# A change to a kernel

A Trainium2 kernel in Tile. Each change is traced through the code before it is run; then its result is given, and at the end why.

## The inputs

From the reference program:

~~~python
kernel_name = 'mk_hybrid_d1_jaxref_r8_c8e238'
~~~

The reference program's inputs, by name, type and shape:

~~~text
L0_attn_a_x: float32 [4, 512, 256]
L0_attn_a_W_Q: float32 [16, 256, 128]
L0_attn_a_W_K: float32 [16, 256, 128]
L0_attn_a_W_V: float32 [16, 256, 128]
L0_attn_a_W_O: float32 [16, 128, 256]
L0_attn_a_b_Q: float32 [16, 128]
L0_attn_a_b_K: float32 [16, 128]
L0_attn_a_b_V: float32 [16, 128]
L0_attn_a_b_O: float32 [256]
L0_attn_b_Wqa: float32 [256, 64]
L0_attn_b_Wqb: float32 [64, 3072]
L0_attn_b_Wkva: float32 [256, 128]
L0_attn_b_Wkvb: float32 [64, 4096]
L0_attn_b_Wout: float32 [2048, 256]
L0_ffn_conv_w: float32 [256, 2]
L0_ffn_Wq: float32 [256, 128]
L0_ffn_Wk: float32 [256, 128]
L0_ffn_Wv: float32 [256, 256]
L0_ffn_Wg: float32 [256, 256]
L0_ffn_router_w: float32 [16, 16, 2]
L0_ffn_Wout: float32 [256, 256]
~~~

## The kernel

This version passes the check below. Parts that the changes do not touch are left out, as marked.

~~~python
# ... lines 1 to 3 stand in the diff
import concourse.bass as bass
import concourse.tile as tile
from concourse import mybir
from concourse._compat import with_exitstack
from concourse.masks import make_causal_mask, make_identity
F32 = mybir.dt.float32
I32 = mybir.dt.int32
AF = mybir.ActivationFunctionType
ALU = mybir.AluOpType
# ... lines 13 to 15 left out
P = 128
B, S, D = 4, 512, 256
NT = S // P
DC = D // P
H = 16
DH = 128
RANK = 64
NOPE, ROPE, VDIM = 128, 64, 128
QHEAD = NOPE + ROPE
HDK, HDV = 8, 16
DK, DV = 128, 256
NIN = 2 * DK + 2 * DV + H
EPS = 1e-5
MASK = -1e30
@with_exitstack
def network(ctx: ExitStack, tc: tile.TileContext, ins: dict, out: bass.AP):
    nc = tc.nc
    const = ctx.enter_context(tc.tile_pool(name="const", bufs=1))
    xpool = ctx.enter_context(tc.tile_pool(name="x", bufs=1))
    xtpool = ctx.enter_context(tc.tile_pool(name="xT", bufs=4))
    lnpool = ctx.enter_context(tc.tile_pool(name="ln", bufs=2))
    gpool = ctx.enter_context(tc.tile_pool(name="g", bufs=1))
# ... lines 38 to 40 left out
    dram = ctx.enter_context(tc.tile_pool(name="dram", bufs=1, space=DRAM))
# ... lines 42 to 44 left out
    def ps_tp():
        return psum.tile([P, 512], F32, tag="tp", name="ps_tp", bufs=2)
# ... lines 47 to 56 left out
    for i in range(2):
        slots.update({f"wq{i}": S, f"wk{i}": S, f"wv{i}": 2 * S, f"wo{i}": 2 * S})
        slots.update({f"qT{i}": S, f"kT{i}": S, f"v{i}": 4 * S, f"probs{i}": 4 * S})
        slots.update({f"squares{i}": 5 * D, f"turned{i}": 5 * D})
    for i in range(4):
        slots[f"zT{i}"] = 2 * S
    def slot(tag, name, cols=None):
        return wpool.tile([P, slots[tag]], F32, tag=tag, name=name)[:, : cols or slots[tag]]
    def load_x(b):
        for t in range(NT):
# ... lines 67 to 72 left out
    minus_half = const.tile([P, 8], F32, name="minus_half")
    nc.gpsimd.memset(minus_half, -0.5)
    def new_xT():
        return xtpool.tile([P, DC, S], F32, tag="xT", name="xT")
    def run(job):
        for _ in job:
            pass
    class Lane:
        def __init__(self):
            self.jobs = []
        def add(self, *jobs):
            self.jobs.extend(jobs)
        def step(self):
            while self.jobs:
                try:
                    return next(self.jobs[0])
                except StopIteration:
                    self.jobs.pop(0)
    norms, work = Lane(), Lane()
    last_lane = [work]
    def beside(times=1):
        for _ in range(times):
# ... lines 95 to 116 stand in the diff
                xn, x[b][t], AF.Identity, bias=shift[:, t : t + 1], scale=rstd[:, t : t + 1]
            )
            return xn
        def transpose(t, xn):
            pt = ps_tp()
            for c in range(DC):
# ... lines 123 to 129 stand in the diff
            yield
            for i in range(2):
                transpose(t + i, normed[i])
            yield
        take(xT)
    Q = 32
    NQ = P // Q
    NB = NT * (NT + 1) // 2
    first_block = [k * NT - k * (k - 1) // 2 for k in range(NT)]
    def attention_full(events, prologue, prologue_end):
        HG = 4
        units = [(b, h) for b in range(B) for h in range(H)]
        n = len(units)
        wq, wk, wv, wo = {}, {}, {}, {}
        def load_pair(p, w):
            h = 2 * p % H
            name = "wq" if w is wq else "wk"
            w[p] = slot(f"{name}{p % 2}", name).rearrange("p (c n) -> p c n", c=DC)
            nc.sync.dma_start(w[p], ins["a_" + name][:, :, h * DH : (h + 2) * DH])
        def load_values(g):
            h = HG * g % H
            wv[g] = slot(f"wv{g % 2}", "wv").rearrange("p (c n) -> p c n", c=DC)
            nc.sync.dma_start(wv[g], ins["a_wv"][:, :, h * DH : (h + HG) * DH])
        def load_output(g):
            h = HG * g % H
            wo[g] = slot(f"wo{g % 2}", "wo").rearrange("p (h n) -> p h n", h=HG)
            nc.sync.dma_start(wo[g], ins["a_wo"][:, h : h + HG, :])
        load_values(0)
        load_pair(0, wq)
# ... lines 159 to 161 left out
        load_pair(1, wq)
        load_values(1)
        bo = slot("bo", "bo")
# ... lines 165 to 172 left out
        def keep(b):
            def take(xT):
                xTs[b] = xT
            return take
        def take_bias(b):
            def take():
# ... lines 179 to 183 left out
        values, queries, keys, probs, squares, turned, zTs = {}, {}, {}, {}, {}, {}, {}
# ... lines 185 to 198 left out
        def project(u, w):
            b, h = units[u]
            ps = ps_mm()
            for c in range(DC):
                nc.tensor.matmul(
                    ps,
                    lhsT=w[u // 2][:, c, (u % 2) * DH : (u % 2 + 1) * DH],
                    rhs=xTs[b][:, c, :],
                    start=(c == 0),
                    stop=(c == DC - 1),
                )
            if w is wq:
                queries[u] = slot(f"qT{u % 2}", "qT")
                nc.scalar.activation(
                    queries[u], ps, AF.Identity, bias=bq[:, h : h + 1], scale=scale
                )
            else:
                keys[u] = slot(f"kT{u % 2}", "kT")
                nc.vector.tensor_scalar(keys[u], ps, bias[:, 1, h : h + 1], None, ALU.add)
        def score(u, t):
            if t == 0:
                pr = slot(f"probs{u % 2}", "probs").rearrange("p (t k) -> p t k", t=NT)
                nmax = small.tile([P, 4], F32, tag="nmax", name="nmax")
                total = small.tile([P, 4], F32, tag="total", name="total")
                probs[u] = pr, nmax, total
            pr, nmax, total = probs[u]
            m = (t + 1) * P
            ps = ps_sc()
            nc.tensor.matmul(
                ps[:, :m],
                lhsT=queries[u][:, t * P : (t + 1) * P],
                rhs=keys[u][:, :m],
                start=True,
                stop=True,
            )
            nc.vector.tensor_tensor_reduce(
                ps[:, :m], ps[:, :m], mask[:, S - m :], -1.0, 3.0e38, ALU.add, ALU.min, nmax[:, t : t + 1]
            )
            nc.scalar.activation(
                pr[:, t, :m],
                ps[:, :m],
                AF.Exp,
                bias=nmax[:, t : t + 1],
                scale=-1.0,
                accum_out=total[:, t : t + 1],
            )
        def divide(u):
            pr, _, total = probs[u]
# ... lines 247 to 253 left out
        def turn(u, k):
            if k == 0:
                squares[u] = slot(f"squares{u % 2}", "squares")
            f, m = first_block[k], NT - k
            nc.vector.transpose(
                squares[u].rearrange("p (j n b) -> p n j b", j=NQ, b=Q)[:, f : f + m],
                probs[u][0][:, k:, k * P : (k + 1) * P].rearrange("p t (j b) -> p t j b", b=Q),
            )
        def carry(u):
# ... lines 263 to 266 left out
            rows = way.rearrange("(i q) (j n) -> j q i n", i=NQ, j=NQ)
# ... lines 268 to 271 left out
        def mix(u):
# ... lines 273 to 286 left out
            if u % 2 == 0:
                pair = slot(f"zT{u // 2 % 4}", "zT").rearrange(
# ... lines 289 to 294 left out
        def output(g, t):
            b = HG * g // H
            po = ps_mm()
            for i in range(HG):
                nc.tensor.matmul(
                    po[:, :D],
                    lhsT=zTs[HG * g + i][:, t].rearrange("p i b -> p (i b)"),
                    rhs=wo[g][:, i, :],
                    start=(i == 0),
                    stop=(i == HG - 1),
                )
            nc.vector.tensor_tensor(x[b][t], x[b][t], po[:, :D], ALU.add)
        groups = n // HG
        def load(i):
# ... lines 309 to 311 left out
            pair = (i + 3) // 2
# ... lines 313 to 371 left out
    HT = NT // 2
    gslots = dict(w0=HT * DV, w1=HT * DV, cx=DC * HT * P, q=HT * DK, gd=HT * (DV + H))
    gslots.update({f"kv{l}": HT * (DK + DV) for l in range(B)})
    def wide(tag, half, name=None, cols=None):
        tile_ = gpool.tile([P, gslots[tag]], F32, tag=f"{tag}_{half}", name=name or tag)
        return tile_[:, : cols or gslots[tag]]
    def gated_weights():
# ... lines 379 to 394 left out
        nc.gpsimd.affine_select(
            per_head, per_head, [[-P, DC], [HDV, H]], ALU.is_ge, 0.0, base=HDV - 1, channel_multiplier=-1
# ... lines 397 to 399 left out
        diff = gpool.tile([P, DC], F32, name="diff")
        nc.vector.tensor_tensor(diff, rw[:, :, 0], rw[:, :, 1], ALU.subtract)
        for c in range(DC):
            nc.vector.tensor_scalar(
                per_head[:, c, :], per_head[:, c, :], diff[:, c : c + 1], None, ALU.mult
# ... lines 405 to 424 left out
        yield
        mean = gpool.tile([P, DC, H], F32, name="mean")
        for c in range(DC):
            by_head = w_in[:, c, 2 * DK : 2 * DK + DV].rearrange("p (h d) -> p h d", d=HDV)
            nc.vector.tensor_reduce(mean[:, c, :], by_head, AX.X, ALU.add)
            nc.vector.tensor_scalar(mean[:, c, :], mean[:, c, :], 1.0 / HDV, None, ALU.mult)
            nc.vector.tensor_tensor(
                by_head, by_head, mean[:, c, :].unsqueeze(2).to_broadcast([P, H, HDV]), ALU.subtract
# ... lines 433 to 444 stand in the diff
            )
        yield
        if l:
            for c in range(DC):
                nc.vector.scalar_tensor_tensor(
# ... lines 450 to 464 stand in the diff
                    nc.tensor.matmul(
                        ps[:, : hi - lo],
                        lhsT=cx[:, c, i * P : (i + 1) * P],
                        rhs=w_in[:, c, lo:hi],
                        start=(c == 0),
                        stop=(c == DC - 1),
                    )
                if lo:
                    nc.scalar.copy(gd[:, i, :], ps[:, : DV + H])
                else:
                    nc.scalar.copy(q[:, i, :], ps[:, :DK])
                    nc.scalar.copy(kv[:, i, :], ps[:, DK:])
                yield
        gate, dl = gd[:, :, :DV], gd[:, :, DV:]
# ... lines 479 to 492 stand in the diff
                nc.gpsimd.tensor_tensor(tmp[dst], a_, b_, ALU.mult)
                if dst == 1:
                    yield
            yield
            nc.gpsimd.tensor_tensor(lo, tmp[0], tmp[1], ALU.subtract)
# ... lines 498 to 527 stand in the diff
            nc.vector.tensor_copy(count, e[:, 0])
        nc.vector.reciprocal(count, count)
        nc.vector.tensor_scalar(gap, gap, 1.0, HDK**-0.5 / 4, ALU.add, ALU.mult)
        nc.vector.tensor_tensor(gap, gap, count, ALU.mult)
        turn_q = rotate(q) if l else iter(())
        next(turn_q, None)
        yield
        nc.vector.scalar_tensor_tensor(gate, thg, 1.0, gate, ALU.add, ALU.mult)
# ... lines 536 to 564 stand in the diff
        if l:
            weigh(nc.gpsimd, part[1], 1)
        yield
        if l > 1:
            weigh(nc.gpsimd, part[2], 2)
        if l:
            nc.vector.tensor_tensor(o, o, part[1], ALU.add)
            yield
        if l > 2:
            weigh(nc.vector, part[1], 3)
            yield
        for m in range(2, l + 1):
# ... lines 577 to 591 stand in the diff
        )
        nc.gpsimd.tensor_tensor(o, o, gate, ALU.mult)
        yield
        for _ in range(3):
            nc.vector.tensor_tensor(square, root, root, ALU.mult)
# ... lines 597 to 607 stand in the diff
                )
        nc.scalar.copy(oT.rearrange("p t n -> p (t n)"), pt)
        yield
        for i, t in enumerate(tiles):
            po = ps_mm()
            for c in range(DC):
                nc.tensor.matmul(
                    po[:, :D],
                    lhsT=oT[:, i, c * P : (c + 1) * P],
# ... lines 617 to 620 left out
            nc.vector.tensor_tensor(x[l][t], x[l][t], po[:, :D], ALU.add)
            if after:
                after(l, t)
            yield
    def in_turn(*jobs):
        jobs = list(jobs)
        while jobs:
            for job in list(jobs):
                try:
                    next(job)
                    yield
                except StopIteration:
                    jobs.remove(job)
    OCT = H // 8
    lower, upper = slice(0, RANK), slice(RANK, P)
    tables = dram.tile([P, 3 * S], F32, name="tables")
    to_queries = dram.tile([P, OCT * S], F32, name="to_queries")
    to_output = [dram.tile([P, 4 * D], F32, name=f"to_output{o}") for o in range(OCT)]
    def lowrank_weights():
        cos, sin = wide("kv0", 0, "cos", S), wide("kv0", 1, "sin", S)
        wkv_flat = wide("kv1", 0, "wkv", S)
        wkv = wkv_flat.rearrange("p (c a i r) -> p c a i r", c=DC, a=2, i=2)
        pe = ins["b_wqpe"].rearrange("r i (o s p) d -> r i o s p d", s=2, p=4)
        wqT, wkT, wvT, queries, wq = [], [], [], [], []
# ... lines 645 to 653 left out
        places = [("kv1", 1), ("kv2", 0), ("kv2", 1), ("kv3", 0), ("kv3", 1), ("q", 0)]
        for i, place in enumerate(places):
            h0, h1 = 3 * i, min(H, 3 * i + 3)
            part = wide(*place, "wout", (h1 - h0) * D).rearrange("p (h d) -> p h d", d=D)
# ... lines 658 to 660 left out
        for i in range(2):
            nc.sync.dma_start(wkv[:, :, 0, i, :], ins["b_wkva"][:, :, :RANK])
            for block in range(2):
                for odd in range(2):
                    to = block * 32 + odd * 16
                    at = odd * 32 + block * 16
                    rows = slice(i * RANK + to, i * RANK + to + 16)
# ... lines 668 to 675 left out
        for o in range(OCT):
            for i in range(2):
                for block in range(2):
                    for odd in range(2):
                        to = block * 32 + odd * 16
                        at = odd * 32 + block * 16
# ... lines 682 to 694 left out
            nc.scalar.copy(wq[o][lower], ps[lower, :].rearrange("r (s p k) -> r p s k", s=2, p=4))
            yield
        for i, part in enumerate((cos, sin, wkv_flat)):
            nc.sync.dma_start(tables[:, i * S : (i + 1) * S], part)
        yield
        for o in range(OCT):
            nc.sync.dma_start(to_queries[:, o * S : (o + 1) * S], queries[o])
        yield
        outs = []
        for q in range(H // 4):
            outs.append(wide(f"w{q // 2}", q % 2, "wvo"))
            ps = ps_mm()
            for j in range(2):
                for i, half in enumerate((lower, upper)):
                    h = 4 * q + 2 * i + j
                    nc.tensor.matmul(
                        ps[half, j * D : (j + 1) * D],
# ... lines 712 to 716 left out
            nc.scalar.copy(outs[q], ps)
            yield
        for q in range(H // 4):
            nc.sync.dma_start(to_output[q // 2][:, q % 2 * S : (q % 2 + 1) * S], outs[q])
        yield
    def attention_lowrank(xTs, events):
        scale = 1.0 / math.sqrt(QHEAD)
        partner = [(i + 16) % 32 for i in range(32)]
# ... lines 725 to 744 stand in the diff
            lw["wkv"] = wkv.rearrange("p (c a i r) -> p c a i r", c=DC, a=2, i=2)
        def load_last():
            lw["wvo"] = []
            for o in range(OCT):
                part = slot(f"wo{o}", "wvo")
                nc.sync.dma_start(part, to_output[o])
                lw["wvo"].append(part.rearrange("p (i d) -> p i d", i=4))
        def buffers():
            mask = lw["mask"] = slot("mask", "mask_b")
            nc.gpsimd.memset(mask[:, : S - 32], 0.0)
            for h in range(4):
                nc.gpsimd.tensor_copy(mask[h * 32 : (h + 1) * 32, S - 32 :], causal[:32, :32])
            lw["probs"] = {}
            lw["probsT"] = {}
        def split(tag, k):
            flat = slot(tag, f"probsT{k}")
            lw["probsT"][k] = flat[:, : 2 * S].rearrange("p (b q) -> p b q", b=2)
            return flat[:, 2 * S :]
        def probs_of(t, parts):
            m = (t + 1) * P
            lw["probs"][t] = [part[:, i : i + m] for part in parts for i in range(0, part.shape[-1], m)]
            for i in range(3):
                nc.gpsimd.memset(lw["probs"][t][i][:, t * P + (i + 1) * 32 :], 0.0)
# ... lines 768 to 775 stand in the diff
            nc.scalar.copy(first[lower], rank[lower])
            nc.scalar.copy(second[upper], rank[upper])
            def rest():
                nc.vector.stream_shuffle(t2, t2, partner)
                nc.gpsimd.tensor_tensor(second[lower], t1[lower], t2[lower], ALU.add)
                nc.gpsimd.tensor_tensor(first[upper], t1[upper], t2[upper], ALU.add)
            return rest
        def compress_queries(b):
            qas[b] = slot("wk0", "qa")
            ps = ps_mm()
            for c in range(DC):
                nc.tensor.matmul(
                    ps,
                    lhsT=lw["wqa"][:, c].rearrange("p i r -> p (i r)"),
                    rhs=xTs[b][:, c, :],
                    start=(c == 0),
                    stop=(c == DC - 1),
                )
            nc.scalar.activation(qas[b], ps, AF.Copy, scale=scale)
        def compress_keys(b):
            pk = [ps_mm() for _ in range(2)]
            for i in range(2):
                for c in range(DC):
                    nc.tensor.matmul(
                        pk[i],
                        lhsT=lw["wkv"][:, c, i].rearrange("p i r -> p (i r)"),
# ... lines 802 to 805 left out
            keys[b] = [slot(f"{tag}{b % 2}", f"kTb{s}") for s, tag in enumerate(("qT", "kT"))]
            rotated(*(k.rearrange("p (i q) -> p i q", q=32) for k in keys[b]), pk)()
        def compress_values(b):
            vals[b] = rests[b % 2].rearrange("p (t r) -> p t r", t=NT)
            pc = ps_mm()
            for t in range(NT):
                for c in range(DC):
                    nc.tensor.matmul(
                        pc[:, t * RANK : (t + 1) * RANK],
                        lhsT=xTs[b][:, c, t * P : (t + 1) * P],
                        rhs=lw["wkv"][:, c, 0, 0, :],
                        start=(c == 0),
                        stop=(c == DC - 1),
                    )
            nc.vector.tensor_copy(vals[b], pc[:, : NT * RANK].rearrange("p (t r) -> p t r", r=RANK))
        def project(b, o, p):
# ... lines 822 to 828 stand in the diff
                nc.tensor.matmul(
                    ps,
                    lhsT=lw["wq"][half, o, p].rearrange("r s k -> r (s k)"),
                    rhs=qas[b][half, :],
                    start=True,
                    stop=True,
                )
            q = queries[b, o]
            return rotated(q[0][:, :, p, :], q[1][:, :, p, :], pq)
        sums, rests = {}, {}
        def score(u, i):
            b, o, s, t = units[u]
            q, kT, probs = queries[b, o][s], keys[b][s], lw["probs"][t]
            if i == 0:
                nmax = small.tile([P, 4], F32, tag="nmax", name="nmax")
                total = small.tile([P, 4], F32, tag="total", name="total")
                sums[u] = nmax, total
            nmax, total = sums[u]
            m = t * P + (i + 1) * 32
            ps = ps_sc()[:, :m]
            nc.tensor.matmul(
                ps,
                lhsT=q[:, m // 32 - 1].rearrange("p h q -> p (h q)"),
                rhs=kT[:, :m],
                start=True,
                stop=True,
            )
            nc.vector.tensor_tensor_reduce(
                ps, ps, lw["mask"][:, S - m :], -1.0, 3.0e38, ALU.add, ALU.min, nmax[:, i : i + 1]
            )
            nc.scalar.activation(
                probs[i][:, :m],
                ps,
                AF.Exp,
                bias=nmax[:, i : i + 1],
                scale=-1.0,
                accum_out=total[:, i : i + 1],
            )
        def divide(u):
            t = units[u][3]
            probs = lw["probs"][t]
            inv = small.tile([P, 4], F32, tag="inv", name="inv")
            nc.vector.reciprocal(inv, sums.pop(u)[1])
            for i in range(4):
                m = t * P + (i + 1) * 32
                nc.gpsimd.tensor_scalar(
                    probs[i][:, :m], probs[i][:, :m], inv[:, i : i + 1], 1.0, ALU.mult, ALU.mult
                )
        def turn(u, k):
            t = units[u][3]
            pt = ps_tp()
            for i in range(4):
                nc.tensor.transpose(
                    pt.rearrange("p (h i q) -> p h i q", h=4, i=4)[:, :, i, :],
                    lw["probs"][t][i][:, k * P : (k + 1) * P],
                    ident,
                )
            to = lw["probsT"][k][:, t % 2, :]
            if k == 1 and t > 1:
# ... lines 888 to 894 stand in the diff
            if k == 0:
                open_bank.append(ps_pz())
            pz = open_bank[-1]
            first = 0 if k < t else 1
            for i in range(2):
                nc.tensor.matmul(
                    pz[i * RANK : (i + 1) * RANK, first * 256 :],
                    lhsT=vals[b][:, k, :],
                    rhs=lw["probsT"][k][:, first:, i * 256 : (i + 1) * 256],
                    start=(k == 0),
# ... lines 905 to 923 stand in the diff
                )
            nc.vector.tensor_tensor(x[b][t], x[b][t], po[:, :D], ALU.add)
        def prologue(i):
# ... lines 927 to 992 stand in the diff
    def keep_lowrank(b):
        def take(xT):
            lowrank_in[b] = xT
        return take
    def finished(layer, l):
        complete.add((layer, l))
        if layer == 0 and l > 1:
            norms.add(norm(l, keep_lowrank(l)))
        return
        yield
    def then_gated(layer, l, after=None):
# ... lines 1004 to 1014 stand in the diff
        if b and b < B and h == 6:
            norms.add(norm(b - 1, then_gated(0, b - 1)))
        if (b, h) == (B - 1, 0):
            assert (0, 0) in complete
            norms.add(norm(0, keep_lowrank(0)))
    def during_lowrank(u, b, jb):
        if u == 0:
            assert (0, 1) in complete
# ... lines 1023 to 1038 stand in the diff
    j = np.arange(ROPE // 2, dtype=f)
    theta = f(10000.0) ** (f(-2.0) * j / f(ROPE))
    ang = (np.arange(S, dtype=f)[None, :] * theta[:, None].astype(f)).astype(f)
    c, s = np.cos(ang).astype(f), np.sin(ang).astype(f)
    cos = np.concatenate([np.ones((RANK, S), f), c, c])
    sin = np.concatenate([np.zeros((RANK, S), f), -s, s])
    inv = f(1.0) / f(10000.0) ** (np.arange(0, HDK, 2, dtype=f) / f(HDK))
    ang = (np.arange(1, B, dtype=f)[:, None] * inv[None, :].astype(f)).astype(f)
    rot = np.stack([np.cos(ang), np.sin(ang)]).astype(f)
    return {"c_cos": cos, "c_sin": sin, "c_rot": rot}
def _layout(inp):
    def rows(w):
# ... lines 1051 to 1053 left out
    def heads(w):
        return w.transpose(1, 0, 2).reshape(D, H * DH)
    wqb = a("L0_attn_b_Wqb").reshape(RANK, H, QHEAD)
# ... lines 1057 to 1061 left out
    qpe = wqb[:, :, NOPE:]
    wv = a("L0_ffn_Wv")
    laid = {
        "x": a("L0_attn_a_x"),
        "a_wq": rows(heads(a("L0_attn_a_W_Q"))),
        "a_wk": rows(heads(a("L0_attn_a_W_K"))),
        "a_wv": rows(heads(a("L0_attn_a_W_V"))),
# ... lines 1069 to 1071 left out
        "b_wqa": rows(a("L0_attn_b_Wqa")),
        "b_wkva": rows(np.concatenate([wkva[:, :RANK], pe[:, straight], pe[:, swapped]], axis=1)),
# ... lines 1074 to 1102 left out
~~~

## The check

Each version is built for the chip and then run in the instruction-level simulator with its race detector on. The run must end, and the outputs must be finite and agree with the reference within bounds. A version can fail by a data race, a semaphore race, a deadlock, NaN or inf, wrong values, a read of memory that it has not written, or a refusal by the build. The simulator fills memory that was never written with NaN and refuses most reads of bytes that still belong to an earlier tile. Tile gives a tile its slot at its first write; tiles of one tag take their slots in the order in which the code first writes them, while other ready work may be reordered; a deadlock over slots is found when the kernel is built.

## Change 1, to the kernel above

~~~diff
--- before.py
+++ after.py
@@ -1,3 +1,4 @@
+import itertools
 import math
 from contextlib import ExitStack
 import numpy as np
@@ -95,22 +96,23 @@
             lanes = [norms, work] if last_lane[0] is work else [work, norms]
             last_lane[0] = lanes[0] if lanes[0].jobs else lanes[1]
             last_lane[0].step()
-    def norm(b, take, extra=None):
+    def norm(b, take, extra=None, tiles=range(NT), xT=None):
         stats = lnpool.tile([P, NT, 6], F32, name="stats")
         mv = lnpool.tile([P, NT, 2], F32, name="mv")
-        for t in range(NT):
+        for t in tiles:
             nc.vector.bn_stats(stats[:, t, :], x[b][t])
             nc.vector.bn_aggr(mv[:, t, :], stats[:, t, :])
             yield
         rstd = lnpool.tile([P, NT], F32, name="rstd")
-        nc.gpsimd.tensor_scalar(rstd, mv[:, :, 1], EPS, None, ALU.add)
-        nc.gpsimd.tensor_tensor(rstd, rstd, minus_half[:, :NT], ALU.pow)
         shift = lnpool.tile([P, NT], F32, name="shift")
-        nc.gpsimd.tensor_tensor(shift, mv[:, :, 0], rstd, ALU.mult)
-        nc.gpsimd.tensor_scalar(shift, shift, -1.0, 1.0, ALU.mult, ALU.mult)
-        yield
-        yield
-        xT = new_xT()
+        some = slice(tiles[0], tiles[-1] + 1)
+        nc.gpsimd.tensor_scalar(rstd[:, some], mv[:, some, 1], EPS, None, ALU.add)
+        nc.gpsimd.tensor_tensor(rstd[:, some], rstd[:, some], minus_half[:, some], ALU.pow)
+        nc.gpsimd.tensor_tensor(shift[:, some], mv[:, some, 0], rstd[:, some], ALU.mult)
+        nc.gpsimd.tensor_scalar(shift[:, some], shift[:, some], -1.0, 1.0, ALU.mult, ALU.mult)
+        yield
+        yield
+        xT = xT or new_xT()
         def normalise(t):
             xn = lnpool.tile([P, D], F32, name="xn")
             nc.scalar.activation(
@@ -123,7 +125,7 @@
                 nc.tensor.transpose(pt[:, c * P : (c + 1) * P], xn[:, c * P : (c + 1) * P], ident)
             copy = nc.scalar.copy if t % 2 else nc.vector.tensor_copy
             copy(xT[:, :, t * P : (t + 1) * P], pt[:, : DC * P].rearrange("p (c s) -> p c s", c=DC))
-        for t in range(0, NT, 2):
+        for t in tiles[::2]:
             normed = [normalise(t), normalise(t + 1)]
             if extra and t + 2 == NT:
                 extra()
@@ -433,12 +435,16 @@
             )
             yield
     history = {}
-    def gated(layer, l, xT, xT_before, half, after):
-        tiles = range(half * HT, (half + 1) * HT)
-        rows = slice(half * HT * P, (half + 1) * HT * P)
+    def gated(layer, l, xT, xT_before, tiles, half, after):
+        nt, place = len(tiles), tiles[0] // HT
+        rows = slice(tiles[0] * P, (tiles[-1] + 1) * P)
+        first = tiles[0] % HT
+        def past(m):
+            kv, r = history[layer, m, place]
+            return kv[:, first : first + nt, :], r[:, first * H : (first + nt) * H]
         def little(name, cols, tag=None):
-            return gpool.tile([P, cols], F32, tag=f"{tag or name}_{half}", name=name)
-        cx = wide("cx", half).rearrange("p (c s) -> p c s", c=DC)
+            return gpool.tile([P, HT * H], F32, tag=f"{tag or name}_{half}", name=name)[:, :cols]
+        cx = wide("cx", half, "cx", DC * nt * P).rearrange("p (c s) -> p c s", c=DC)
         for c in range(DC):
             nc.gpsimd.tensor_scalar(
                 cx[:, c, :], xT[:, c, rows], conv[:, c, 1:2], 1.0, ALU.mult, ALU.mult
@@ -450,15 +456,15 @@
                     cx[:, c, :], xT_before[:, c, rows], conv[:, c, 0:1], cx[:, c, :], ALU.mult, ALU.add
                 )
             yield
-        th = wide("w0", half, "th").rearrange("p (c s) -> p c s", c=DC)
+        th = wide("w0", half, "th", DC * nt * P).rearrange("p (c s) -> p c s", c=DC)
         nc.scalar.activation(th, cx, AF.Tanh, scale=0.5)
         yield
         nc.vector.scalar_tensor_tensor(cx, th, 1.0, cx, ALU.add, ALU.mult)
         yield
-        q = wide("q", half).rearrange("p (t k) -> p t k", t=HT)
-        kv = wide(f"kv{l}", half, "kv").rearrange("p (t k) -> p t k", t=HT)
-        gd = wide("gd", half).rearrange("p (t k) -> p t k", t=HT)
-        for i in range(HT):
+        q = wide("q", half, "q", nt * DK).rearrange("p (t k) -> p t k", t=nt)
+        kv = wide(f"kv{l}", half, "kv", nt * (DK + DV)).rearrange("p (t k) -> p t k", t=nt)
+        gd = wide("gd", half, "gd", nt * (DV + H)).rearrange("p (t k) -> p t k", t=nt)
+        for i in range(nt):
             for lo, hi in ((0, 512), (512, NIN)):
                 ps = ps_mm()
                 for c in range(DC):
@@ -479,14 +485,14 @@
         turn_tmp = wide("cx", half, "turn")
         def rotate(a):
             qk = a.rearrange("p t (a f j) -> p t a f j", f=2, j=HDK // 2)
-            part = [P, HT, H, HDK // 2]
+            part = [P, nt, H, HDK // 2]
             lo, hi = qk[:, :, :, 0, :], qk[:, :, :, 1, :]
             cos, sin = (
                 rot[:, i, l - 1, :].unsqueeze(1).unsqueeze(1).to_broadcast(part) for i in range(2)
             )
-            size = HT * H * HDK // 2
+            size = nt * H * HDK // 2
             tmp = [
-                turn_tmp[:, i * size : (i + 1) * size].rearrange("p (t a j) -> p t a j", t=HT, a=H)
+                turn_tmp[:, i * size : (i + 1) * size].rearrange("p (t a j) -> p t a j", t=nt, a=H)
                 for i in range(4)
             ]
             for dst, a_, b_ in ((0, lo, cos), (1, hi, sin), (2, hi, cos), (3, lo, sin)):
@@ -498,30 +504,31 @@
             nc.gpsimd.tensor_tensor(hi, tmp[2], tmp[3], ALU.add)
             yield
         turn_k = rotate(kv[:, :, :DK]) if l else iter(())
-        thq = wide("w0", half, "thq", HT * DK).rearrange("p (t k) -> p t k", t=HT)
-        thg = wide("w1", half, "thg").rearrange("p (t v) -> p t v", t=HT)
+        thq = wide("w0", half, "thq", nt * DK).rearrange("p (t k) -> p t k", t=nt)
+        thg = wide("w1", half, "thg", nt * DV).rearrange("p (t v) -> p t v", t=nt)
         nc.scalar.activation(thq, q, AF.Tanh, scale=0.5)
-        r = little("r", HT * H, f"r{l}")
-        by_tile = [r[:, i * H : (i + 1) * H] for i in range(HT)]
-        nc.vector.tensor_scalar(r.rearrange("p (t h) -> p t h", t=HT), dl, -(2.0**-25), None, ALU.is_ge)
-        history[layer, l, half] = kv, r
-        gap = little("gap", HT * H)
+        r = little("r", nt * H, f"r{l}")
+        by_tile = [r[:, i * H : (i + 1) * H] for i in range(nt)]
+        nc.vector.tensor_scalar(r.rearrange("p (t h) -> p t h", t=nt), dl, -(2.0**-25), None, ALU.is_ge)
+        if nt == HT:
+            history[layer, l, place] = kv, r
+        gap = little("gap", nt * H)
         nc.vector.scalar_tensor_tensor(
-            gap.rearrange("p (t h) -> p t h", t=HT), dl, -1.0, dl, ALU.mult, ALU.max
+            gap.rearrange("p (t h) -> p t h", t=nt), dl, -1.0, dl, ALU.mult, ALU.max
         )
         next(turn_k, None)
         yield
         nc.scalar.activation(thg, gate, AF.Tanh, scale=0.5)
-        e = gpool.tile([P, B, HT * H], F32, tag=f"e_{half}", name="e")
+        e = gpool.tile([P, B, HT * H], F32, tag=f"e_{half}", name="e")[:, :, : nt * H]
         for m in range(l + 1):
-            nc.vector.tensor_tensor(e[:, m], r, history[layer, m, half][1], ALU.is_equal)
+            nc.vector.tensor_tensor(e[:, m], r, r if m == l else past(m)[1], ALU.is_equal)
         next(turn_k, None)
         yield
         nc.vector.scalar_tensor_tensor(q, thq, 1.0, q, ALU.add, ALU.mult)
         nc.scalar.activation(gap, gap, AF.Tanh, scale=0.5)
         next(turn_k, None)
         yield
-        count = little("count", HT * H)
+        count = little("count", nt * H)
         if l:
             nc.vector.tensor_reduce(count, e[:, : l + 1].rearrange("p m h -> p h m"), AX.X, ALU.add)
         else:
@@ -536,29 +543,29 @@
         next(turn_q, None)
         yield
         nc.vector.tensor_tensor(
-            e[:, : l + 1], e[:, : l + 1], gap.unsqueeze(1).to_broadcast([P, l + 1, HT * H]), ALU.mult
+            e[:, : l + 1], e[:, : l + 1], gap.unsqueeze(1).to_broadcast([P, l + 1, nt * H]), ALU.mult
         )
         next(turn_q, None)
         yield
-        a = gpool.tile([P, B, HT * H], F32, tag=f"a_{half}", name="a")
-        prod = wide("w0", half, "prod").rearrange("p (i t k) -> p i t k", i=2, t=HT)
+        a = gpool.tile([P, B, HT * H], F32, tag=f"a_{half}", name="a")[:, :, : nt * H]
+        prod = wide("w0", half, "prod", 2 * nt * DK).rearrange("p (i t k) -> p i t k", i=2, t=nt)
         for m in range(l + 1):
-            nc.vector.tensor_tensor(prod[:, m % 2], q, history[layer, m, half][0][:, :, :DK], ALU.mult)
+            nc.vector.tensor_tensor(prod[:, m % 2], q, (kv if m == l else past(m)[0])[:, :, :DK], ALU.mult)
             nc.vector.tensor_reduce(
                 a[:, m], prod[:, m % 2].rearrange("p t (h d) -> p (t h) d", d=HDK), AX.X, ALU.add
             )
             yield
         nc.vector.tensor_tensor(a[:, : l + 1], a[:, : l + 1], e[:, : l + 1], ALU.mult)
         yield
-        o = wide("cx", half, "o").rearrange("p (t v) -> p t v", t=HT)
+        o = wide("cx", half, "o", nt * DV).rearrange("p (t v) -> p t v", t=nt)
         part = [o] + [
-            wide(f"w{i}", half, "part").rearrange("p (t v) -> p t v", t=HT) for i in range(min(l, 2))
+            wide(f"w{i}", half, "part", nt * DV).rearrange("p (t v) -> p t v", t=nt) for i in range(min(l, 2))
         ]
         def weigh(engine, to, m):
             engine.tensor_tensor(
                 to.rearrange("p t (h d) -> p t h d", d=HDV),
-                history[layer, m, half][0][:, :, DK:].rearrange("p t (h d) -> p t h d", d=HDV),
-                a[:, m].rearrange("p (t h) -> p t h", t=HT).unsqueeze(3).to_broadcast([P, HT, H, HDV]),
+                (kv if m == l else past(m)[0])[:, :, DK:].rearrange("p t (h d) -> p t h d", d=HDV),
+                a[:, m].rearrange("p (t h) -> p t h", t=nt).unsqueeze(3).to_broadcast([P, nt, H, HDV]),
                 ALU.mult,
             )
         weigh(nc.vector, o, 0)
@@ -577,15 +584,15 @@
             nc.vector.tensor_tensor(o, o, part[(m - 1) % 2 + 1], ALU.add)
             yield
         og = o.rearrange("p t (h d) -> p (t h) d", d=HDV)
-        sq = wide("w0", half, "sq").rearrange("p (n d) -> p n d", d=HDV)
+        sq = wide("w0", half, "sq", nt * DV).rearrange("p (n d) -> p n d", d=HDV)
         nc.scalar.activation(sq, og, AF.Square)
         yield
-        var = little("var", HT * H)
+        var = little("var", nt * H)
         nc.vector.tensor_reduce(var, sq, AX.X, ALU.add)
         nc.vector.tensor_scalar(var, var, 1.0 / HDV, EPS, ALU.mult, ALU.add)
         yield
-        half_var, root = little("half_var", HT * H, "gap"), little("root", HT * H)
-        square = little("square", HT * H, "count")
+        half_var, root = little("half_var", nt * H, "gap"), little("root", nt * H)
+        square = little("square", nt * H, "count")
         nc.vector.tensor_scalar(half_var, var, -0.5, None, ALU.mult)
         nc.vector.tensor_scalar(
             root.bitcast(I32), var.bitcast(I32), -0.5, float(0x5F3759DF), ALU.mult, ALU.add
@@ -597,11 +604,11 @@
             nc.vector.tensor_tensor(square, square, half_var, ALU.mult)
             nc.vector.scalar_tensor_tensor(root, square, 1.5, root, ALU.add, ALU.mult)
             yield
-        nc.vector.tensor_tensor(og, og, root.unsqueeze(2).to_broadcast([P, HT * H, HDV]), ALU.mult)
-        yield
-        oT = wide("w1", half, "oT").rearrange("p (t n) -> p t n", t=HT)
-        pt = ps_tp()
-        for i in range(HT):
+        nc.vector.tensor_tensor(og, og, root.unsqueeze(2).to_broadcast([P, nt * H, HDV]), ALU.mult)
+        yield
+        oT = wide("w1", half, "oT", nt * DV).rearrange("p (t n) -> p t n", t=nt)
+        pt = ps_tp()[:, : nt * DC * P]
+        for i in range(nt):
             for c in range(DC):
                 nc.tensor.transpose(
                     pt[:, (i * DC + c) * P : (i * DC + c + 1) * P], o[:, i, c * P : (c + 1) * P], ident
@@ -725,20 +732,23 @@
         lw, qas, keys, vals, queries = {}, {}, {}, {}, {}
         octets = [(b, o) for b in range(B) for o in range(OCT)]
         units = [(b, o, s, t) for b, o in octets for s in range(2) for t in range(NT)]
+        units.sort(key=lambda unit: (unit[0], unit[0] == B - 1 and unit[3] // 2))
         n, per_batch = len(units), OCT * 8
         def load_first():
             wqa = slot("bo", "wqa").rearrange("p (c i r) -> p c i r", c=DC, i=2)
             for i in range(2):
                 nc.sync.dma_start(wqa[:, :, i, :], ins["b_wqa"])
             lw["wqa"] = wqa
-        def load_tables():
-            angles, wq = slot("wv1", "angles"), slot("wv0", "wqb")
+        def load_queries():
+            wq = slot("wv0", "wqb")
+            nc.sync.dma_start(wq, to_queries)
+            lw["wq"] = wq.rearrange("r (o p s k) -> r o p s k", o=OCT, p=4, s=2)
+        def load_angles():
+            angles = slot("wv1", "angles")
             nc.sync.dma_start(angles, tables[:, : 2 * S])
-            nc.sync.dma_start(wq, to_queries)
             lw["cos"], lw["sin"] = (
                 angles[:, i * S : (i + 1) * S].rearrange("p (i q) -> p i q", q=32) for i in range(2)
             )
-            lw["wq"] = wq.rearrange("r (o p s k) -> r o p s k", o=OCT, p=4, s=2)
         def load_keys():
             wkv = slot("wq1", "wkv")
             nc.sync.dma_start(wkv, tables[:, 2 * S :])
@@ -768,8 +778,8 @@
         def rotated(first, second, ps):
             rank, straight = (p.rearrange("p (i q) -> p i q", q=32) for p in ps)
             t1, t2 = (
-                slot(tag, "turns").rearrange("p (i q) -> p i q", q=32)
-                for tag in ("wq0", "wk1")
+                slot(tag, "turns", S).rearrange("p (i q) -> p i q", q=32)
+                for tag in ("wq0", lw["turn"])
             )
             nc.vector.tensor_tensor(t1, straight, lw["cos"], ALU.mult)
             nc.vector.tensor_tensor(t2, straight, lw["sin"], ALU.mult)
@@ -822,7 +832,7 @@
             if p == 0:
                 queries[b, o] = [
                     slot(tag, f"qTb{s}").rearrange("p (i h q) -> p i h q", h=4, q=32)
-                    for s, tag in enumerate((("probs0", "queries")[o % 2], f"v{o % 2}"))
+                    for s, tag in enumerate((("queries", "probs0")[o % 2], f"v{o % 2}"))
                 ]
             pq = [ps_mm() for _ in range(2)]
             for ps, half in zip(pq, (lower, upper)):
@@ -888,7 +898,7 @@
                 nc.vector.tensor_copy(to, pt)
             else:
                 nc.scalar.copy(to, pt)
-        quads = {}
+        quads, turns = {}, itertools.count()
         open_bank = []
         def values(u, k):
             b, o, s, t = units[u]
@@ -905,19 +915,17 @@
                     stop=(k == t),
                 )
             if k == t:
-                if t == 1:
-                    quads[b, o, s] = slot(f"zT{1 + u // NT % 3}", "zTb").rearrange(
-                        "p (t n) -> p t n", t=NT
+                if s == 0:
+                    quads[b, o, t // 2] = slot(f"zT{1 + next(turns) % 3}", "zTb").rearrange(
+                        "p (s n) -> p s n", s=2
                     )
-                nc.vector.tensor_copy(
-                    quads[b, o, s][:, t - 1 : t + 1, :].rearrange("p b n -> p (b n)"), open_bank.pop()
-                )
+                nc.vector.tensor_copy(quads[b, o, t // 2][:, s, :], open_bank.pop())
         def output(b, o, t):
             po = ps_mm()
             for i in range(4):
                 nc.tensor.matmul(
                     po[:, :D],
-                    lhsT=quads[b, o, i // 2][:, t, (i % 2) * P : (i % 2 + 1) * P],
+                    lhsT=quads[b, o, t // 2][:, i // 2, t % 2 * D + i % 2 * P :][:, :P],
                     rhs=lw["wvo"][o][:, i, :],
                     start=(i == 0),
                     stop=(i == 3),
@@ -927,66 +935,87 @@
             stage = i - H * B
             if i == H * (B - 1):
                 load_first()
+            elif stage == -4:
+                load_queries()
             elif stage == -3:
-                load_tables()
+                load_angles()
+                compress_queries(0)
             elif stage == -2:
+                lw["turn"] = "probs_2"
+                project(0, 0, 0)()
+            elif stage == -1:
                 load_keys()
-                compress_queries(0)
+                project(0, 0, 2)()
+            elif stage == 0:
+                project(0, 0, 3)()
+                buffers()
+                probs_of(0, [split(f"squares{k}", k) for k in range(2)])
+                probs_of(3, [slot("probs1", "probs3")])
+        def prologue_end(i):
+            stage = i - H * B
+            if stage == -2:
+                project(0, 0, 1)()
             elif stage == -1:
                 compress_keys(0)
-                project(0, 0, 0)()
-            elif stage == 0:
-                buffers()
-                halves = [split(f"squares{k}", k) for k in range(2)]
-                project(0, 0, 2)()
-                probs_of(0, halves)
-                probs_of(2, [slot("probs_2", "probs2")])
-                probs_of(3, [slot("probs1", "probs3")])
-        def prologue_end(i):
-            if i - H * B in (-1, 0):
-                project(0, 0, 3 + 2 * (i - H * B))()
-        pair_at = {(1, 0): 0, (3, 1): 1, (5, 0): 2, (6, 1): 3}
-        output_at = {(1, 1): 0, (1, 3): 1, (3, 0): 2, (3, 3): 3}
-        compress_at = {(7, 3): compress_queries, (10, 3): compress_keys, (11, 3): compress_values}
-        beside_at = ((0, 1, 0, 1), (1, 1, 1, 1), (1, 1, 1, 1), (1, 2, 1, 2))
+        plan = [[[] for _ in range(4)] for _ in range(n + 3)]
+        def at(u, i, what, *args):
+            plan[u][i].append((what, args))
+        def project_at(u, i, *pair):
+            at(u, i, lambda: later.append(project(*pair)))
+        for q, (b, o) in enumerate(octets):
+            u = 8 * q
+            if q + 1 < len(octets):
+                places = ((0, 1), (1, 2), (2, 1), (3, 0)) if q + 2 == len(octets) else ((1, 0), (3, 1), (5, 0), (6, 1))
+                for p, (j, i) in enumerate(places):
+                    project_at(u + j, i, *octets[q + 1], p)
+            if b + 1 < B:
+                places = (9, 1), (9, 3), (11, 0), (11, 3)
+            elif o == 0:
+                places = (7, 1), (7, 3), (15, 1), (15, 3)
+            else:
+                places = (2, 2), (2, 3), (10, 0), (10, 1)
+            for t, (j, i) in enumerate(places):
+                at(u + j, i, output, b, o, t)
+            if o == 0 and b + 1 < B:
+                for what, j in ((compress_queries, 7), (compress_keys, 10), (compress_values, 11)):
+                    at(u + j, 3, what, b + 1)
+        beside_at = ((1, 1, 0, 1), (1, 1, 1, 1), (1, 2, 1, 1), (1, 2, 2, 2))
+        later = []
         def loop(former):
-            later = []
             for u in range(n + 3):
-                octet, j = divmod(u, 8)
                 b, jb = divmod(u, per_batch)
                 if u in (1, 2):
                     former(n + u)
                     if u == 1:
+                        lw["turn"] = "wk1"
                         probs_of(1, [slot("zT0", "probs1")])
+                        probs_of(2, [slot("probs_2", "probs2")])
                         rests.update(enumerate(split(f"turned{k}", 2 + k) for k in range(2)))
                         compress_values(0)
                     else:
                         load_last()
                 events(u, b, jb)
                 for i in range(4):
-                    if u > 2 and i <= units[u - 3][3] and units[u - 3][3] % 2:
-                        values(u - 3, i)
-                    if u < n:
+                    ks = [i] if b < B - 1 else [2 * i, 2 * i + 1]
+                    for k in ks:
+                        if u > 2 and k <= units[u - 3][3] and units[u - 3][3] % 2:
+                            values(u - 3, k)
+                    if b < B - 1:
                         score(u, i)
-                    if 1 < u < n + 2 and i <= units[u - 2][3]:
-                        turn(u - 2, i)
+                    for k in ks:
+                        if 1 < u < n + 2 and k <= units[u - 2][3]:
+                            turn(u - 2, k)
+                    if B - 1 == b:
+                        score(u, i)
                     if i == 0 and 0 < u <= n:
                         divide(u - 1)
                     if later:
                         later.pop()()
-                    if octet + 1 < len(octets) and (j, i) in pair_at:
-                        later.append(project(*octets[octet + 1], pair_at[j, i]))
-                    if u < n and octet and (j, i) in output_at:
-                        output(*octets[octet - 1], output_at[j, i])
-                    if u == n + 2 and not i:
-                        output(*octets[-1], 0)
-                        output(*octets[-1], 1)
-                    if b + 1 < B and (jb, i) in compress_at:
-                        compress_at[jb, i](b + 1)
-                    beside(beside_at[j % NT][i] * (1 if b < B - 1 else 2))
-            output(*octets[-1], 2)
-            output(*octets[-1], 3)
+                    for what, args in plan[u][i]:
+                        what(*args)
+                    beside(beside_at[units[u][3]][i] if b < B - 1 else 3 if jb > 7 else 2)
         return prologue, prologue_end, loop
+    HALVES = [range(HT), range(HT, NT)]
     gated_in = [{}, {}]
     lowrank_in = {}
     complete = set()
@@ -1004,11 +1033,17 @@
         def take(xT):
             gated_in[layer][l] = xT
             halves = [
-                gated(layer, l, xT, gated_in[layer].get(l - 1), half, after)
+                gated(layer, l, xT, gated_in[layer].get(l - 1), HALVES[half], half, after)
                 for half in range(2)
             ]
             work.add(in_turn(*halves), finished(layer, l))
         return take
+    def last_half(xT):
+        gated_in[1][B - 1] = xT
+        work.add(gated(1, B - 1, xT, gated_in[1][B - 2], HALVES[0], 0, store))
+    def last_quarters(xT):
+        jobs = [gated(1, B - 1, xT, gated_in[1][B - 2], [t], t % 2, store) for t in HALVES[1]]
+        work.add(in_turn(*jobs))
     def during_full(i, b, h):
         if (b, h) == (0, 1):
             work.add(gated_weights(), lowrank_weights())
@@ -1023,16 +1058,18 @@
             norms.add(norm(1, keep_lowrank(1)))
         if u == 3:
             norms.add(norm(B - 1, then_gated(0, B - 1)))
-        if b and jb == 4:
+        if (b, jb) == (B - 1, 11):
+            norms.add(norm(B - 1, last_half, tiles=HALVES[0]))
+        if 0 < b < B and jb == 4:
             norms.add(norm(b - 1, then_gated(1, b - 1, store)))
     def store(b, t):
         nc.sync.dma_start(out[b, t * P : (t + 1) * P, :], x[b][t])
     prologue, prologue_end, loop = attention_lowrank(lowrank_in, during_lowrank)
     loop(attention_full(during_full, prologue, prologue_end))
+    while norms.jobs:
+        beside()
+    norms.add(norm(B - 1, last_quarters, tiles=HALVES[1], xT=gated_in[1][B - 1]))
     while norms.jobs or work.jobs:
-        beside()
-    run(norm(B - 1, then_gated(1, B - 1, store)))
-    while work.jobs:
         beside()
 def _constants():
     f = np.float32
~~~

### Trace

1. The hunks, in order.
   - `itertools` import.
   - `norm` takes `tiles` and `xT`, with sliced `mv`, `rstd` and `shift`.
   - `gated` takes `tiles`, sizes by `nt`, uses `place` and `past(m)`, and pads `little` to `HT*H`.
   - Low rank: `units.sort`, split loads, `lw["turn"]`, and a swap of `queries`/`probs0`.
   - `quads` is now keyed by `t // 2`, in slots `zT{1 + next(turns) % 3}`, and `output` has new indices.
   - New prologue stages; a `plan` table replaces `output_at` and `pair_at`.
   - For the last batch two `k` run per `i`, and `score` comes after `turn`.
   - Tail: `last_half` at (3, 11), then `last_quarters` after the loop.

2. `norm` with part of the tiles. `some = slice(0, 2)` or `slice(2, 4)`; `bn_aggr` fills exactly `mv[:, some]`, and `rstd` and `shift` are read only for those t. `tiles[::2]` gives 0 or 2, and each trip does t and t+1. The second call fills columns 256:512 of the xT that `last_half` kept. The tile has its two halves written before the readers of each half. No unwritten byte is read here.

3. `gated` with nt = 1. `tiles[0]` = 2 or 3, so `place` = 1 and `first` = 0 or 1. `past(m)` slices `kv[:, first:first+1]` and `r[:, first*16:(first+1)*16]`, and history[1, m, 1] was stored by the nt = 2 runs. For m = l it uses the local `kv` and `r`, so the missing history entry is not read. `half = t % 2` gives separate tags 0 and 1. The transpose uses 1*2*128 = 256 columns of `pt`, which matches `[:, : nt * DC * P]`. For `prod`, 2*1*128 = 256 is within w0's 512.

4. The sorted units, per_batch 16 and n 64. Batches 0 to 2 keep the order o, s, t. Batch 3 is: 48..51 = o0 (s0t0, s0t1, s1t0, s1t1), 52..55 = o1 likewise, 56..59 = o0 (s0t2, s0t3, s1t2, s1t3), 60..63 = o1 likewise.

5. Query slots: does octet 7 overwrite a live tile? It takes `probs0` and `v1`, projected at u = 48..51. The former holder, octet 5, is last scored at u = 47. The fourth piece is queued at (51, 0), and its rest is popped at (51, 1), ahead of unit 52. The prologue fills octet 0, and `lw["turn"]` moves off `probs_2` at u = 1 before `probs_of(2, ...)`. These orders hold.

6. Quads, early octets. `values(u-3, k)` copies at k == t, t odd. For octet q: turn 2q is first written at 8q+4, turn 2q+1 at 8q+6, and the s = 1 halves at 8q+8 and at 8q+10. Outputs stand at 8q+9 (t0, t1) and 8q+11 (t2, t3). Each reads after its copy. Slot reuse three turns on: turn 2q+3 at 8q+14 follows the outputs at 8q+9, and turn 2q+4 at 8q+20 follows 8q+11.

7. Index mapping. The bank holds 256 columns for even t, then 256 for odd t. `[:, i // 2, t % 2 * D + i % 2 * P :][:, :P]` picks s, parity and the 128-column piece. That agrees with the layout of `pz[..., first * 256:]`.

8. Quads, last batch, tiles 0 and 1. Unit 49 is copied at u = 52 and unit 51 at 54; o0 outputs run at 55. Units 53 and 55 are copied at 56 and (58, i=0); o1 outputs run at (58, 2) and (58, 3). `norm(B - 1, last_half)` joins at u = 59, after both additions to x[3][0] and x[3][1].

9. Quads, last batch, tiles 2 and 3. For o0: unit 57 is copied at (60, 1), unit 59 at (62, 1), and outputs run at 63. For o1, q = 7 and base is 56: `places = (2, 2), (2, 3), (10, 0), (10, 1)` puts `output(3, 1, 2)` at `plan[66][0]` and `output(3, 1, 3)` at `plan[66][1]`. Is unit 63 (o1, s1, t3) copied by then? At u = 66, b = 4, so ks = [2i, 2i+1]. At i = 0 `values(63, 0)` and `values(63, 1)` run. The copy `quads[b, o, t // 2][:, s, :]` needs k == t == 3, which comes at i = 1.

10. So at (66, 0) the tile quads[3, 1, 1] holds only s = 0, from unit 61 at (64, 1). `output(3, 1, 2)` issues four matmuls, and i = 2 and i = 3 read `[:, 1, 0:256]`, columns 512:768 of the slot. Nothing has written them under this tile. It is turn 15, slot zT1, last held by turn 12, whose bytes lie there. Tile orders conflicting accesses as the code writes them, so the later copy becomes a write after this read and cannot supply it. The replaced code ran `output(*octets[-1], 2)` and 3 after the loop, which covered exactly this. The read precedes its write on every schedule.

11. Probabilities, last batch. `score(u)` and `turn(u-2)` now share a t. At u = 58, i = 0: turn(56, 0), turn(56, 1), then score(58, 0) writes `probs[2][0][:, :288]`. At i = 1, turn(56, 2) reads all four parts at 256:384, part 0 included. Columns 256:288 of part 0 are then unit 58's undivided exponentials. For t = 3, score(59, 0) likewise overwrites 0:416 before turn(57, 2) and turn(57, 3). This is a second fault, finite and wrong. For t = 0 and 1 all turns fall at i = 0 ahead of the score, so those hold.

12. Ranking. The overwritten probabilities would show only when outputs are compared. The read of the unwritten half of quads[3, 1, 1] stops the run at the matmul itself, since the slot's bytes still belong to turn 12's tile. No slot cycle appears in the printed lines, and shapes stay legal. The forecast is a refused read of another tile's data in `output(3, 1, 2)`.

Verdict before the run: it reads memory that it has not written, or goes out of bounds (chance of passing: 3 in 100).

### Result

The version read memory that it had not written, or went out of bounds.

~~~text
RuntimeError: Attempt to read data for sbuf tensor zTb_10380 (id: 1508) accessed memory that's potentially conflicting with
  - zTb_9382 (line 65, id: 1383)
~~~

## Trying a fix

Steps 9 and 10 found it: `zTb_10380` is turn 15's `quads[3, 1, 1]`, `zTb_9382` turn 12's tile in zT1. Running all four `k` at `i == 0` puts the copy before `plan[66][0]`, and also mends step 11's overwritten probabilities, which moving the outputs would leave.

~~~diff
--- before.py
+++ after.py
@@ -997,5 +997,5 @@
                 events(u, b, jb)
                 for i in range(4):
-                    ks = [i] if b < B - 1 else [2 * i, 2 * i + 1]
+                    ks = [i] if b < B - 1 else range(4) if i == 0 else []
                     for k in ks:
                         if u > 2 and k <= units[u - 3][3] and units[u - 3][3] % 2:
~~~

At (66, 0) `values(63, 3)` now copies the s = 1 half before `output(3, 1, 2)`. In the last batch every `turn(u - 2, k)` precedes `score(u, 0)`, so no exponentials overwrite a block still to be transposed. `values(u - 3, k)` still reads `probsT` before the turns rewrite it. Four turns in a row cycle through two PSUM buffers, each evacuated at once, so no slot cycle is expected. The left-out lines and the quarter-tile tail remain the risk. Chance of passing: 86 in 100.

The patched version passed the check.

The run confirms that the refused read is gone and the outputs agree with the reference; the patched version was not run on a chip. The patch cures the fault: the copy now precedes the output. It gives up the last batch's spread of two `k` per `i`. `places = ... (10, 1), (10, 2)` would mend this read alone. No run isolates step 11's overwriting, so its share is not proven.

## Why change 1 failed

The rule that decides the case comes from the check's statement: most reads of bytes that still belong to an earlier tile are refused, and this matmul's read is one of them. A copy that the code writes after its reader cannot supply that reader. Before the change, the last octet's third and fourth outputs stood after the loop, behind every copy.

The second fault, by the code, breaks the rule that a buffer's last reader must come before its next writer. Before the change, units sharing one `probs` tile were four apart, so turns two units later came ahead of the overwriting.

By the code's order, a chip would multiply turn 12's stale s = 1 values and give wrong rows (not run).

The trace in hindsight. The forecast was right. Step 10 decided it, on the count in step 9. The result settles that the read of the unwritten half is met and refused. Step 11's second fault stands by the code, but no run shows it alone. The patched version does not have it: in the last batch all turns of a unit stand at `i == 0`, ahead of `score`. The trace's pairing of turns 15 and 12 fits the message, which names both tiles as `zTb` but gives no turn. The deciding order of read and copy did not rest on left-out lines.

To carry over. When a change moves consumers into a schedule table and alters how many pieces a producer does per step, recount for every group, the last one included, the step of the final piece's copy against the step of each reader. Where units reuse one buffer, recount also the step of its last reader against the step of its next writer.
